# A change to a kernel

A Trainium2 kernel in Tile for eight cores. Each change is traced through the code before it is run; then its result is given, and at the end why.

## The inputs

From the reference program:

~~~python
kernel_name = 'mk_adj_resnorm_d2_adj_r2_01cb90'
~~~

The reference program's inputs, by name, type and shape, before any split over the cores:

~~~text
x: bfloat16 [128, 128, 128]
adj: bfloat16 [128, 128]
L0_gnn_W1: bfloat16 [256, 128]
L0_gnn_b1: bfloat16 [256]
L0_gnn_g1: bfloat16 [256]
L0_gnn_be1: bfloat16 [256]
L0_gnn_W2: bfloat16 [128, 256]
L0_gnn_b2: bfloat16 [128]
L0_gnn_g2: bfloat16 [128]
L0_gnn_be2: bfloat16 [128]
L1_gnn_Wg0: bfloat16 [128, 128]
L1_gnn_bg0: bfloat16 [128]
L1_gnn_Wg1: bfloat16 [128, 128]
L1_gnn_bg1: bfloat16 [128]
L1_gnn_Wih: bfloat16 [4, 512, 128]
L1_gnn_Whh: bfloat16 [4, 512, 128]
L1_gnn_bih: bfloat16 [4, 512]
L1_gnn_bhh: bfloat16 [4, 512]
~~~

## The kernel

This version passes the check below.

~~~python
from concourse import mybir
BF = mybir.dt.bfloat16
F32 = mybir.dt.float32
ACT = mybir.ActivationFunctionType
ALU = mybir.AluOpType
AX = mybir.AxisListType
GROUPS = [list(range(8))]
EPS = 1e-5
NB = 16
NS = 4
GB = NB // NS
ROWS = 16384.0
GATE = {"i": 0, "o": 3, "f": 1, "g": 2}
SIGNAL = 110.0
LEAD = 5000.0
GRAIN = 60.0
def input_shard_spec():
    return {"x": (("core_a", "core_b", "hbm"), None, None)}
def kernel(tc, ins, outs):
    nc = tc.nc
    out = outs[0]
    pe, dve, act, pool = nc.tensor, nc.vector, nc.scalar, nc.gpsimd
    def mm(o, l, r, start, stop=True):
        pe.matmul(o, l, r, start=start, stop=stop, skip_group_check=True)
    with (
        tc.sbuf_pool(name="const", bufs=1) as cp,
        tc.sbuf_pool(name="work", bufs=2) as wp,
        tc.psum_pool(name="psg", bufs=8) as psg,
    ):
        def bank(n=512, dt=F32):
            return psg.tile([128, 512 if dt == F32 else 1024], dt, name="g")[:, 0:n]
        act.preload_act_table_set("sigmoid_and_others")
        adjn = cp.tile([128, 128], BF, name="adjn")
        nc.sync.dma_start(out=adjn[:], in_=ins["adj"][:, :])
        x = cp.tile([128, NB, 128], BF, name="x")
        for i in range(4):
            eng = nc.scalar if i % 2 == 0 else nc.sync
            eng.dma_start(out=x[:, 4 * i:4 * i + 4, :], in_=ins["x"][4 * i:4 * i + 4].rearrange("b n d -> n b d"))
        w1n = cp.tile([128, 2, 128], BF, name="w1n")
        nc.scalar.dma_start(out=w1n[:], in_=ins["L0_gnn_W1"].rearrange("(c p) d -> p c d", p=128))
        w2n = cp.tile([128, 256], BF, name="w2n")
        nc.sync.dma_start(out=w2n[:], in_=ins["L0_gnn_W2"][:, :])
        wihn = cp.tile([128, 4, 4, 128], BF, name="wihn")
        nc.sync.dma_start(out=wihn[:], in_=ins["L1_gnn_Wih"].rearrange("s (p r) h -> p s r h", r=4))
        vec = cp.tile([6, 128], BF, name="vec")
        nc.sync.dma_start(out=vec[0:2, :], in_=ins["L0_gnn_g1"].rearrange("(c p) -> c p", p=128))
        nc.sync.dma_start(out=vec[2:4, :], in_=ins["L0_gnn_be1"].rearrange("(c p) -> c p", p=128))
        nc.sync.dma_start(out=vec[4:5, :], in_=ins["L0_gnn_g2"].rearrange("(c p) -> c p", p=128))
        nc.sync.dma_start(out=vec[5:6, :], in_=ins["L0_gnn_be2"].rearrange("(c p) -> c p", p=128))
        whhn = cp.tile([128, 3, 4, 128], BF, name="whhn")
        nc.sync.dma_start(out=whhn[:], in_=ins["L1_gnn_Whh"][1:4].rearrange("s (p r) h -> p s r h", r=4))
        wg = cp.tile([128, 2, 128], BF, name="wg")
        nc.sync.dma_start(out=wg[:, 0, :], in_=ins["L1_gnn_Wg0"][:, :])
        nc.sync.dma_start(out=wg[:, 1, :], in_=ins["L1_gnn_Wg1"][:, :])
        bvec = cp.tile([32, 128], BF, name="bvec")
        bias2 = cp.tile([128, 16, 128], BF, name="bias2")
        bgb = cp.tile([128, 2, 128], BF, name="bgb")
        ones = cp.tile([128, 512], BF, name="ones")
        idf = cp.tile([128, 128], F32, name="idf")
        dve.memset(idf[:], 0.0)
        dve.memset(ones[:], 1.0)
        pool.affine_select(out=idf[:], in_=idf[:], compare_op=ALU.not_equal, fill=1.0, base=0, pattern=[[-1, 128]], channel_multiplier=1)
        wps = bank()
        for _ in range(4):
            mm(wps[:], ones[:, 0:128], ones[:], True)
        idx = cp.tile([128, 129], BF, name="idx")
        dve.memset(idx[:, 128:129], 1.0)
        mhalf = cp.tile([128, 16], F32, name="mhalf")
        dve.memset(mhalf[:], -0.5)
        onec = cp.tile([128, 1], F32, name="onec")
        dve.memset(onec[:], 1.0)
        yr = cp.tile([128, NB, 132], BF, name="yr")
        dve.memset(yr[:, :, 128:129], 1.0)
        dve.memset(bias2[:], 0.0)
        for row, src in enumerate(("L1_gnn_bih", "L1_gnn_bhh")):
            nc.sync.dma_start(out=bvec[16 * row:16 * row + 16, :], in_=ins[src].rearrange("s (g p) -> (s g) p", p=128))
            nc.sync.dma_start(out=bias2[row:row + 1], in_=ins[src].rearrange("s (g p) -> (s g) p", p=128).unsqueeze(0))
        for i, src in enumerate(("L1_gnn_bg0", "L1_gnn_bg1")):
            nc.sync.dma_start(out=bgb[:, i, :], in_=ins[src].rearrange("(o p) -> o p", o=1).to_broadcast([128, 128]))
        dve.tensor_copy(idx[:, 0:128], idf[:])
        idb = idx[:, 0:128]
        noti = cp.tile([128, 128], F32, name="noti")
        dve.tensor_scalar(noti[:], idf[:], -1.0, 1.0, op0=ALU.mult, op1=ALU.add)
        ap = bank(129)
        mm(ap[:], adjn[:], idx[:], True)
        for _ in range(4):
            mm(wps[:], adjn[:], ones[:], True)
        junk = cp.tile([128, 128], F32, name="junk")
        dg = cp.tile([128, 2], F32, name="dg")
        dve.scalar_tensor_tensor(junk[:], adjn[:], 1.0, noti[:], ALU.mult, ALU.mult, accum_out=dg[:, 0:1])
        dve.scalar_tensor_tensor(dg[:, 1:2], ap[:, 128:129], 1.0, dg[:, 0:1], ALU.add, ALU.add)
        dinv = cp.tile([128, 1], F32, name="dinv")
        pool.tensor_tensor(dinv[:], dg[:, 1:2], mhalf[:, 0:1], ALU.pow)
        ant = cp.tile([128, 128], F32, name="ant")
        dve.tensor_tensor(ant[:], ap[:, 0:128], idf[:], ALU.add)
        bT = cp.tile([128, 128], BF, name="bT")
        dve.tensor_scalar(bT[:], ant[:], dinv[:], None, op0=ALU.mult)
        adi = cp.tile([128, 256], BF, name="adi")
        dve.tensor_copy(adi[:, 0:128], ap[:, 0:128])
        dve.tensor_copy(adi[:, 128:256], idf[:])
        adjT = adi[:, 0:128]
        for k in range(4):
            ps = bank()
            mm(ps, bT[:], x[:, 4 * k:4 * k + 4, :], True)
            o = yr[:, 4 * k:4 * k + 4, 0:128]
            src = ps.rearrange("p (b d) -> p b d", d=128)
            if k % 2 == 0:
                act.activation(o, src, ACT.Copy, scale=dinv[:, 0:1])
            else:
                dve.tensor_scalar(o, src, dinv[:], None, op0=ALU.mult)
        ps = bank(256, BF)
        for c in range(2):
            pe.transpose(ps[:, 128 * c:128 * c + 128], w1n[:, c, :], idb)
        w1t = cp.tile([128, 256], BF, name="w1t")
        act.copy(w1t[:], ps)
        gp = bank(129)
        for b in range(NB):
            mm(gp, yr[:, b, 0:128], yr[:, b, 0:129], b == 0, b == NB - 1)
        gh = cp.tile([128, 129], BF, name="gh")
        dve.tensor_copy(gh[:], gp)
        gl = cp.tile([128, 129], BF, name="gl")
        dve.tensor_tensor(gl[:], gp, gh[:], ALU.subtract)
        tp = bank(258)
        for i, part in enumerate((gh, gl)):
            for c in range(2):
                mm(tp[:, 129 * c:129 * c + 129], w1t[:, 128 * c:128 * c + 128], part[:], i == 0 and c == 0, i == 1)
        st1 = cp.tile([128, 6], F32, name="st1")
        ysum = tp.rearrange("p (c d) -> p c d", c=2)[:, :, 128]
        dve.tensor_scalar(st1[:, 0:2], ysum, 1.0 / ROWS, None, op0=ALU.mult)
        dve.tensor_scalar(st1[:, 2:4], ysum, -1.0 / ROWS, None, op0=ALU.mult)
        for c in range(2):
            dve.scalar_tensor_tensor(junk[:], tp[:, 129 * c:129 * c + 128], 1.0 / ROWS, w1n[:, c, :], ALU.mult, ALU.mult,
                                     accum_out=st1[:, 4 + c:5 + c])
        ev1 = cp.tile([128, 9, 6], F32, name="ev1")
        ev2 = cp.tile([128, 9, 3], F32, name="ev2")
        for ev, n in ((ev1, 2), (ev2, 1)):
            dve.memset(ev[:, 8, 0:2 * n], 0.0)
            dve.memset(ev[:, 8, 2 * n:3 * n], EPS)
        ev3 = [cp.tile([128, 8, 384], BF, name="ev3_%d" % g) for g in range(NS)]
        ev4 = [cp.tile([128, 8, 128], BF, name="ev4_%d" % g) for g in range(NS)]
        with tc.collective(replica_groups=GROUPS, shared_outs=[ev1[:, 0:8], ev2[:, 0:8]] + [e[:] for e in ev3 + ev4], sems=2 + 2 * NS) as cc:
            def bcast(dst, src, k):
                inc = cc.remote_dma_broadcast_einops(dst[:, 0:8], src[:], remote_sem=cc.sems[k], repeat="R p f -> S p R f")
                cc.wait_inc(cc.sems[k], inc, acquire=[dst[:, 0:8]])
            bcast(ev1, st1, 0)
            yT = cp.tile([128, NB, 128], BF, name="yT")
            for i in range(4):
                ps = bank(512, BF)
                for b in range(4):
                    pe.transpose(ps[:, 128 * b:128 * b + 128], yr[:, 4 * i + b, 0:128], idb)
                (act.copy if i % 2 == 0 else dve.tensor_copy)(
                    yT[:, 4 * i:4 * i + 4, :], ps.rearrange("p (b n) -> p b n", n=128))
            ps = bank(6, BF)
            pe.transpose(ps[:], vec[:], idb[0:6, 0:6])
            vc = cp.tile([128, 6], F32, name="vc")
            act.copy(vc[:], ps[:])
            ps = bank(256, BF)
            for c in range(2):
                pe.transpose(ps[:, 128 * c:128 * c + 128], w2n[:, 128 * c:128 * c + 128], idb)
            w2t = cp.tile([128, 2, 128], BF, name="w2t")
            dve.tensor_copy(w2t[:], ps[:].rearrange("p (c o) -> p c o", c=2))
            def bn_coeffs(ev, n, gam, bet, nm):
                s = cp.tile([128, 3 * n], F32, name=nm + "s")
                dve.tensor_reduce(s[:], ev[:].rearrange("p r f -> p f r"), AX.X, ALU.add)
                var = cp.tile([128, n], F32, name=nm + "v")
                for c in range(n):
                    dve.scalar_tensor_tensor(var[:, c:c + 1], s[:, c:c + 1], s[:, n + c:n + c + 1],
                                             s[:, 2 * n + c:2 * n + c + 1], ALU.mult, ALU.add)
                rstd = cp.tile([128, n], F32, name=nm + "r")
                pool.tensor_tensor(rstd[:], var[:], mhalf[:, 0:n], ALU.pow)
                sc = cp.tile([128, n], F32, name=nm + "sc")
                dve.tensor_tensor(sc[:], rstd[:], gam, ALU.mult)
                sh = cp.tile([128, n], F32, name=nm + "sh")
                for c in range(n):
                    dve.scalar_tensor_tensor(sh[:, c:c + 1], sc[:, c:c + 1], s[:, n + c:n + c + 1], bet[:, c:c + 1],
                                             ALU.mult, ALU.add)
                return sc, sh
            hT = cp.tile([128, 2, 2048], BF, name="hT")
            bst = cp.tile([128, 4, 6], F32, name="bst")
            yTf = yT[:].rearrange("p b n -> p (b n)")
            pk = {}
            def w1y(k, c):
                pk[k, c] = bank()
                mm(pk[k, c], w1t[:, 128 * c:128 * c + 128], yTf[:, 512 * k:512 * k + 512], True)
            for kc in range(6):
                w1y(kc // 2, kc % 2)
            wihT = cp.tile([128, 4, 512], BF, name="wihT")
            whhT = cp.tile([128, 4, 512], BF, name="whhT")
            def lstm_weight(dst, src, s, so):
                ps = bank(512, BF)
                for r in range(4):
                    pe.transpose(ps[:, 128 * r:128 * r + 128], src[:, s - so, r, :], idb)
                act.copy(dst[:, s, :].rearrange("h (p r) -> h r p", r=4), ps.rearrange("h (r p) -> h r p", r=4))
            for s in range(3):
                lstm_weight(wihT, wihn, s, 0)
            s1, t1 = bn_coeffs(ev1, 2, vc[:, 0:2], vc[:, 2:4], "b1")
            on_dve = {(0, 1), (1, 1)}
            for k in range(4):
                for c in range(2):
                    if k == 3:
                        w1y(k, c)
                    ps = pk[k, c]
                    o = hT[:, c, 512 * k:512 * k + 512]
                    if (k, c) in on_dve:
                        tmp = wp.tile([128, 512], BF, name="rl")
                        dve.tensor_scalar(tmp[:], ps, s1[:, c:c + 1], t1[:, c:c + 1], op0=ALU.mult, op1=ALU.add)
                        dve.tensor_scalar(o, tmp[:], 0.0, None, op0=ALU.max)
                    else:
                        act.activation(o, ps, ACT.Relu, bias=t1[:, c:c + 1], scale=s1[:, c:c + 1])
                po = bank()
                for c in range(2):
                    mm(po, w2t[:, c, :], hT[:, c, 512 * k:512 * k + 512], c == 0, c == 1)
                dve.bn_stats(bst[:, k, :], po)
            mv = cp.tile([128, 2], F32, name="mv")
            dve.bn_aggr(mv[:], bst[:].rearrange("p k s -> p (k s)"))
            st2 = cp.tile([128, 3], F32, name="st2")
            mm2 = cp.tile([128, 1], F32, name="mm2")
            dve.scalar_tensor_tensor(mm2[:], mv[:, 0:1], mv[:, 0:1], mv[:, 1:2], ALU.mult, ALU.add)
            dve.tensor_scalar(st2[:, 0:1], mv[:, 0:1], 0.125, None, op0=ALU.mult)
            dve.tensor_scalar(st2[:, 1:2], mv[:, 0:1], -0.125, None, op0=ALU.mult)
            dve.tensor_scalar(st2[:, 2:3], mm2[:], 0.125, None, op0=ALU.mult)
            bcast(ev2, st2, 1)
            cen = cp.tile([128, 128], BF, name="cen")
            dve.tensor_scalar(cen[:], idf[:], 1.0 / 128, None, op0=ALU.subtract)
            lstm_weight(wihT, wihn, 3, 0)
            for s in range(1, 4):
                lstm_weight(whhT, whhn, s, 1)
            ps = bank(32, BF)
            pe.transpose(ps, bvec[:], idb[0:32, 0:32])
            bv = cp.tile([128, 32], F32, name="bv")
            act.copy(bv[:], ps)
            bsum = cp.tile([128, 16], F32, name="bsum")
            pool.tensor_tensor(bsum[:], bv[:, 0:16], bv[:, 16:32], ALU.add)
            xT = cp.tile([128, NB, 128], BF, name="xT")
            for i in range(4):
                ps = bank(512, BF)
                for b in range(4):
                    pe.transpose(ps[:, 128 * b:128 * b + 128], x[:, 4 * i + b, :], idb)
                (act.copy if i % 2 else dve.tensor_copy)(
                    xT[:, 4 * i:4 * i + 4, :], ps.rearrange("p (b n) -> p b n", n=128))
            ccw = cp.tile([128, 256], BF, name="ccw")
            dve.tensor_copy(ccw[:, 0:128], cen[:])
            ps = bank(128)
            mm(ps[:], cen[:], wg[:, 0, :], True)
            dve.tensor_copy(ccw[:, 128:256], ps[:])
            s2, t2 = bn_coeffs(ev2, 1, vc[:, 4:5], vc[:, 5:6], "b2")
            w2s = cp.tile([128, 256], BF, name="w2s")
            dve.tensor_scalar(w2s[:], w2n[:], s2[:], None, op0=ALU.mult)
            mz = cp.tile([128, 2, 256], BF, name="mz")
            for c in range(2):
                ps = bank(256)
                mm(ps, w2s[:, 128 * c:128 * c + 128], ccw[:], True)
                (dve.tensor_copy if c else act.copy)(mz[:, c, :], ps)
            ops, last_write, readers = [], {}, {}
            def op(eng, reads, writes, fn, s):
                deps = set()
                for k in reads:
                    if k in last_write:
                        deps.add(last_write[k])
                for k in writes:
                    if k in last_write:
                        deps.add(last_write[k])
                    deps.update(readers.get(k, ()))
                n = len(ops)
                for k in writes:
                    last_write[k] = n
                    readers[k] = []
                for k in reads:
                    if k not in writes:
                        readers.setdefault(k, []).append(n)
                ops.append((eng, deps, fn, s))
            def t_pe(n):
                return 0.513 * n + 3
            def t_act(n, sbuf=False, extra=0):
                return 0.833 * n + (93 if sbuf else 50) + 93 * extra
            def t_dve(n, fast=False):
                return (0.52 if fast else 1.04) * n + 69
            def t_pow(n):
                return 345 + 160 * n
            def tile(shape, name, dt=BF):
                return wp.tile(shape, dt, name=name, bufs=1)
            ov = out.rearrange("b n d -> (b n d)").rearrange("(R g p r d) -> g p R r d", R=8, g=NS, p=128, r=4)
            adj2 = adjT.unsqueeze(1).to_broadcast([128, 2, 128])
            def emit_mm(o, l, r, start, stop=True):
                return lambda e: mm(o, l, r, start, stop)
            def emit_copy(o, a):
                return lambda e: act.copy(o, a) if e == "act" else dve.tensor_copy(o, a)
            def emit_relu(o, a):
                return lambda e: act.activation(o, a, ACT.Relu) if e == "act" else dve.tensor_scalar(o, a, 0.0, None, op0=ALU.max)
            def emit_act(o, a, func, **kw):
                return lambda e: act.activation(o, a, func, **kw)
            def emit_tt(o, a, b, f):
                return lambda e: (pool if e == "pool" else dve).tensor_tensor(o, a, b, f)
            def either(n):
                return {"act": t_act(n), "dve": t_dve(n)}
            def one_set(s):
                k = lambda name: (name, s)
                P = [psg.tile([128, 512], F32, name="g") for _ in range(2)]
                B = [("bank", s, 0), ("bank", s, 1)]
                xt2 = tile([128, 4, 128], "xt2_%d" % s)
                ss = tile([128, 4], "ss%d" % s, F32)
                sq = tile([128, 128], "sq%d" % s)
                zs = tile([128, 4, 256], "zs%d" % s)
                ar = tile([128, 4, 128], "ar%d" % s)
                ir = tile([128, 4, 128], "ir%d" % s)
                var = tile([128, 4], "var%d" % s, F32)
                rstd = tile([128, 4], "rstd%d" % s, F32)
                h1 = tile([128, 4, 128], "h1_%d" % s)
                g1 = tile([128, 4, 128], "g1_%d" % s)
                hc = tile([128, 4, 128], "hc%d" % s)
                op({"dve": 263}, [], [k("xt2")],
                   lambda e: dve.tensor_scalar(xt2[:], xT[:, 4 * s:4 * s + 4, :], t2[:], None, op0=ALU.add), s)
                for i in range(2):
                    for q in (2 * i, 2 * i + 1):
                        b = GB * s + q
                        o = P[i][:, 256 * (q % 2):256 * (q % 2) + 256]
                        op({"pe": t_pe(256)}, [k("xt2")], [B[i]], emit_mm(o, xt2[:, q, :], ccw[:], q % 2 == 0, False), s)
                        for c in range(2):
                            op({"pe": t_pe(256)}, [], [B[i]],
                               emit_mm(o, hT[:, c, 128 * b:128 * b + 128], mz[:, c, :], False, c == 1), s)
                    pr = slice(2 * i, 2 * i + 2)
                    for q in (2 * i, 2 * i + 1):
                        op({"act": t_act(128, extra=1)}, [B[i]], [k("ss%d" % q)],
                           emit_act(sq[:], P[i][:, 256 * (q % 2):256 * (q % 2) + 128], ACT.Square, accum_out=ss[:, q:q + 1]), s)
                    op(either(512), [B[i]], [k("zs%d" % i)], emit_copy(zs[:, pr, :], P[i][:].rearrange("p (b n) -> p b n", n=256)), s)
                    op({"dve": 72}, [k("ss%d" % (2 * i)), k("ss%d" % (2 * i + 1))], [k("var%d" % i)],
                       lambda e, pr=pr: dve.tensor_scalar(var[:, pr], ss[:, pr], 1.0 / 128, EPS, op0=ALU.mult, op1=ALU.add), s)
                    op({"pool": t_pow(2)}, [k("var%d" % i)], [k("rstd%d" % i)],
                       emit_tt(rstd[:, pr], var[:, pr], mhalf[:, 0:2], ALU.pow), s)
                    for q in (2 * i, 2 * i + 1):
                        op({"dve": 130}, [k("rstd%d" % i)], [k("ar%d" % q)],
                           lambda e, q=q: dve.tensor_scalar(ar[:, q, :], adjT, rstd[:, q:q + 1], None, op0=ALU.mult), s)
                acc = [P[i][:, 0:256].rearrange("p (b n) -> p b n", n=128) for i in range(2)]
                for i in range(2):
                    pr = slice(2 * i, 2 * i + 2)
                    op({"pe": t_pe(256)}, [], [B[i]], emit_mm(P[i][:, 0:256], bgb[:, 0, :], adj2, True, False), s)
                    for q in (2 * i, 2 * i + 1):
                        op({"pe": t_pe(128)}, [k("zs%d" % i), k("ar%d" % q)], [B[i]],
                           emit_mm(acc[i][:, q - 2 * i, :], zs[:, q, 128:256], ar[:, q, :], False, True), s)
                    op(either(256), [B[i]], [k("h1%d" % i)], emit_relu(h1[:, pr, :], acc[i]), s)
                    for q in (2 * i, 2 * i + 1):
                        op({"pe": t_pe(128)}, [k("h1%d" % i)], [B[i]],
                           emit_mm(acc[i][:, q - 2 * i, :], h1[:, q, :], wg[:, 1, :], q == 2 * i), s)
                    op(either(256), [B[i]], [k("g1%d" % i)], emit_copy(g1[:, pr, :], acc[i]), s)
                    op({"pe": t_pe(256)}, [], [B[i]], emit_mm(P[i][:, 0:256], bgb[:, 1, :], adj2, True, False), s)
                    for q in (2 * i, 2 * i + 1):
                        op({"pe": t_pe(128)}, [k("g1%d" % i)], [B[i]], emit_mm(acc[i][:, q - 2 * i, :], g1[:, q, :], adjT, False, True), s)
                    op(either(256), [B[i]], [k("hc%d" % i)], emit_relu(hc[:, pr, :], acc[i]), s)
                for q in range(4):
                    op({"pool": 450}, [k("rstd%d" % (q // 2))], [k("ir%d" % q)],
                       lambda e, q=q: pool.tensor_scalar(ir[:, q, :], idb, rstd[:, q:q + 1], None, op0=ALU.mult), s)
                H = [k("hc0"), k("hc1")]
                gates = [tile([128, 4, 256], "ga%d_%d" % (s, i)) for i in range(2)]
                cs = [tile([128, 256], "c%d_%d" % (s, i)) for i in range(2)]
                hs = [tile([128, 256], "h%d_%d" % (s, i)) for i in range(2)]
                th, fc, ig = (tile([128, 256], "%s%d" % (nm, s)) for nm in ("th", "fc", "ig"))
                w1 = {nm: tile([128, 512], "w1%s%d" % (nm, s)) for nm in "igoct"}
                hf = hc[:].rearrange("p b n -> p (b n)")
                for nm, i in (("i", 0), ("g", 1), ("o", 0)):
                    blk = GATE[nm]
                    op({"pe": t_pe(512)}, H, [B[i]], emit_mm(P[i][:], wihT[:, 0, 128 * blk:128 * blk + 128], hf, True), s)
                    op({"act": t_act(512, extra=1)}, [B[i]], [k("w1" + nm)],
                       emit_act(w1[nm][:], P[i][:], ACT.Tanh if nm == "g" else ACT.Sigmoid, bias=bsum[:, blk:blk + 1]), s)
                op({"dve": t_dve(512, True)}, [k("w1i"), k("w1g")], [k("w1c")], emit_tt(w1["c"][:], w1["i"][:], w1["g"][:], ALU.mult), s)
                op({"act": t_act(512, True)}, [k("w1c")], [k("w1t")], emit_act(w1["t"][:], w1["c"][:], ACT.Tanh), s)
                op({"dve": t_dve(512, True)}, [k("w1o"), k("w1t")], H, emit_tt(hf, w1["o"][:], w1["t"][:], ALU.mult), s)
                def step(p, j):
                    nw = 128 // p
                    n = 4 * nw
                    win = hc[:, :, 0:nw * p].rearrange("h b (k j) -> h b k j", j=p)
                    if p == 2:
                        pos = {"i": (0, 0), "o": (0, n), "g": (1, 0), "f": (1, n)}
                    else:
                        pos = {"i": (0, 0), "o": (0, n), "f": (0, 2 * n), "g": (1, 0) if p == 3 else (0, 3 * n)}
                    names = "iog" if j == 0 else "iofg"
                    at = {nm: P[pos[nm][0]][:, pos[nm][1]:pos[nm][1] + n] for nm in names}
                    wt = {nm: slice(128 * GATE[nm], 128 * GATE[nm] + 128) for nm in names}
                    seen = set()
                    for nm in names:
                        bk = pos[nm][0]
                        op({"pe": t_pe(n)}, [], [B[bk]], emit_mm(at[nm], bias2[:, 4 * (p - 1) + GATE[nm], :], ones[:, 0:n], bk not in seen, False), s)
                        seen.add(bk)
                    for nm in names:
                        op({"pe": t_pe(n)}, H, [B[pos[nm][0]]],
                           emit_mm(at[nm].rearrange("h (b k) -> h b k", b=4), wihT[:, p - 1, wt[nm]], win[:, :, :, j], False, j == 0), s)
                    g, c, h = gates[j % 2], cs[j % 2], hs[j % 2]
                    gk, ck, hk = "ga%d" % (j % 2), "c%d" % (j % 2), "h%d" % (j % 2)
                    c0, ck0, h0, hk0 = cs[1 - j % 2], "c%d" % (1 - j % 2), hs[1 - j % 2], "h%d" % (1 - j % 2)
                    if j:
                        for nm in names:
                            op({"pe": t_pe(n)}, [k(hk0)], [B[pos[nm][0]]], emit_mm(at[nm], whhT[:, p - 1, wt[nm]], h0[:, 0:n], False, True), s)
                    ns = 3 if j and p > 2 else 2
                    op({"act": t_act(ns * n)}, [B[0]], [k(gk + "s")],
                       emit_act(g[:, 0:ns, 0:n], P[0][:, 0:ns * n].rearrange("h (s n) -> h s n", s=ns), ACT.Sigmoid), s)
                    fk = gk + "s"
                    if j and p == 2:
                        fk = gk + "f"
                        op({"act": t_act(n)}, [B[1]], [k(fk)], emit_act(g[:, 2, 0:n], at["f"], ACT.Sigmoid), s)
                    op({"act": t_act(n)}, [B[pos["g"][0]]], [k(gk + "g")], emit_act(g[:, 3, 0:n], at["g"], ACT.Tanh), s)
                    if j == 0:
                        op({"dve": t_dve(n, True)}, [k(gk + "s"), k(gk + "g")], [k(ck)], emit_tt(c[:, 0:n], g[:, 0, 0:n], g[:, 3, 0:n], ALU.mult), s)
                    else:
                        op({"dve": t_dve(n, True)}, [k(fk), k(ck0)], [k("fc")], emit_tt(fc[:, 0:n], g[:, 2, 0:n], c0[:, 0:n], ALU.mult), s)
                        op({"dve": t_dve(n, True)}, [k(gk + "s"), k(gk + "g")], [k("ig")], emit_tt(ig[:, 0:n], g[:, 0, 0:n], g[:, 3, 0:n], ALU.mult), s)
                        op({"dve": t_dve(n, True)}, [k("ig"), k("fc")], [k(ck)], emit_tt(c[:, 0:n], ig[:, 0:n], fc[:, 0:n], ALU.add), s)
                    op({"act": t_act(n, True)}, [k(ck)], [k("th")], emit_act(th[:, 0:n], c[:, 0:n], ACT.Tanh), s)
                    if j == p - 1:
                        op({"dve": t_dve(n)}, [k(gk + "s"), k("th")], H,
                           emit_tt(win[:, :, :, j], g[:, 1, 0:n].rearrange("h (b k) -> h b k", b=4),
                                   th[:, 0:n].rearrange("h (b k) -> h b k", b=4), ALU.mult), s)
                    else:
                        op({"dve": t_dve(n, True)}, [k(gk + "s"), k("th")], [k(hk)], emit_tt(h[:, 0:n], g[:, 1, 0:n], th[:, 0:n], ALU.mult), s)
                x1T = tile([128, 512], "x1T%d" % s)
                hcf = hc[:].rearrange("h b (k r) -> h (b k) r", r=4)
                x1f = x1T[:].rearrange("h (k r) -> h k r", r=4)
                def back(rs, ev, sem, nm):
                    n = len(rs)
                    pf = P[1][:, 0:128 * n]
                    part = [pf[:, 128 * a:128 * a + 128] for a in range(n)]
                    for a, r in enumerate(rs):
                        op({"pe": t_pe(128)}, [k("x1T")], [B[1]], emit_mm(part[a], x1f[:, :, r], cen[:], a == 0, False), s)
                    for a, r in enumerate(rs):
                        op({"pe": t_pe(128)}, H, [B[1]], emit_mm(part[a], hcf[:, :, r], cen[:], False, True), s)
                    ssb = tile([128, n], "b%ss%d" % (nm, s), F32)
                    sqb = tile([128, 128], "b%sq%d" % (nm, s))
                    vb = tile([128, n], "b%sv%d" % (nm, s), F32)
                    rb = tile([128, n], "b%sr%d" % (nm, s), F32)
                    ob = tile([128, 128 * n], "b%so%d" % (nm, s))
                    bs = tile([128, n, 6], "b%sb%d" % (nm, s), F32)
                    mv = tile([128, n, 2], "b%sm%d" % (nm, s), F32)
                    if n == 1:
                        op({"act": t_act(128, extra=1)}, [B[1]], [k(nm + "s")], emit_act(sqb[:], pf, ACT.Square, accum_out=ssb[:]), s)
                        op({"dve": 70}, [k(nm + "s")], [k(nm + "v")],
                           lambda e: dve.tensor_scalar(vb[:], ssb[:], 1.0 / 128, EPS, op0=ALU.mult, op1=ALU.add), s)
                    else:
                        for a in range(n):
                            op({"dve": 198}, [B[1]], [k(nm + "b%d" % a)], lambda e, a=a: dve.bn_stats(bs[:, a, :], part[a]), s)
                        for a in range(n):
                            op({"dve": 75}, [k(nm + "b%d" % a)], [k(nm + "m%d" % a)], lambda e, a=a: dve.bn_aggr(mv[:, a, :], bs[:, a, :]), s)
                        op({"dve": 70}, [k(nm + "m%d" % a) for a in range(n)], [k(nm + "v")],
                           lambda e: dve.tensor_scalar(vb[:], mv[:, :, 1], EPS, None, op0=ALU.add), s)
                    op({"pool": t_pow(n)}, [k(nm + "v")], [k(nm + "r")], emit_tt(rb[:], vb[:], mhalf[:, 0:n], ALU.pow), s)
                    for a in range(n):
                        def norm(e, a=a):
                            o = ob[:, 128 * a:128 * a + 128]
                            if e == "act":
                                act.activation(o, part[a], ACT.Copy, scale=rb[:, a:a + 1])
                            else:
                                dve.tensor_scalar(o, part[a], rb[:, a:a + 1], None, op0=ALU.mult)
                        op({"act": t_act(128, extra=1), "dve": t_dve(128)}, [k(nm + "r"), B[1]], [k(nm + "o%d" % a)], norm, s)
                    def send(e):
                        bcast(ev, ob, sem)
                        nc.sync.dma_start(out=ov[s][:, :, rs[0]:rs[-1] + 1, :], in_=ev[:].rearrange("p R (r d) -> p R r d", d=128))
                    op({"pool": 60}, [k(nm + "o%d" % a) for a in range(n)], [k(nm + "sent")], send, s)
                for p in (2, 3):
                    for j in range(p):
                        step(p, j)
                for q in range(4):
                    op({"pe": t_pe(128)}, [k("zs%d" % (q // 2)), k("ir%d" % q)], [B[1]],
                       emit_mm(P[1][:, 128 * q:128 * q + 128], zs[:, q, 0:128], ir[:, q, :], q == 0), s)
                op(either(512), [B[1]], [k("x1T")], emit_copy(x1T[:], P[1][:]), s)
                step(4, 0)
                back((0, 1, 2), ev3[s], 2 + s, "e")
                for j in range(1, 4):
                    step(4, j)
                back((3,), ev4[s], 2 + NS + s, "f")
            for s in range(NS):
                one_set(s)
            tail = [0.0] * len(ops)
            users = [[] for _ in ops]
            for i, o in enumerate(ops):
                for d in o[1]:
                    users[d].append(i)
            for i in reversed(range(len(ops))):
                tail[i] = min(ops[i][0].values()) + max((tail[u] + SIGNAL for u in users[i]), default=0.0)
            prio = [tail[i] + LEAD * (NS - 1 - o[3]) for i, o in enumerate(ops)]
            free = dict.fromkeys(("pe", "act", "dve", "pool"), 0.0)
            end, where = [None] * len(ops), [None] * len(ops)
            left = [len(o[1]) for o in ops]
            ready = {i for i in range(len(ops)) if not left[i]}
            order = []
            while ready:
                best = None
                for i in ready:
                    eng, deps, fn, s = ops[i]
                    for e, t in eng.items():
                        at = max([free[e]] + [end[d] + (0 if where[d] == e == "pe" else SIGNAL) for d in deps])
                        if best is None or (at // GRAIN, -prio[i], at + t) < best[0]:
                            best = ((at // GRAIN, -prio[i], at + t), i, e, at, t)
                _, i, e, at, t = best
                ready.remove(i)
                free[e] = end[i] = at + t
                where[i] = e
                order.append((at, len(order), i, e))
                for u in users[i]:
                    left[u] -= 1
                    if not left[u]:
                        ready.add(u)
            with tc.manual_schedule():
                for _, _, i, e in order:
                    ops[i][2](e)
~~~

## The check

Each version is built for the chip and then run in the instruction-level simulator with its race detector on. The run must end, and the outputs must be finite and agree with the reference within bounds. A version can fail by a data race, a semaphore race, a deadlock, NaN or inf, wrong values, a read of memory that it has not written, or a refusal by the build. The simulator fills memory that was never written with NaN and refuses most reads of bytes that still belong to an earlier tile. Tile gives a tile its slot at its first write; tiles of one tag take their slots in the order in which the code first writes them, while other ready work may be reordered; a deadlock over slots is found when the kernel is built.

## Change 1, to the kernel above

~~~diff
--- before.py
+++ after.py
@@ -1,4 +1,5 @@
 from concourse import mybir
+from concourse.libnrt import PhysicalAddress, get_dma_mask_from_physical, logical_to_physical_core_id
 BF = mybir.dt.bfloat16
 F32 = mybir.dt.float32
 ACT = mybir.ActivationFunctionType
@@ -142,6 +143,17 @@
             def bcast(dst, src, k):
                 inc = cc.remote_dma_broadcast_einops(dst[:, 0:8], src[:], remote_sem=cc.sems[k], repeat="R p f -> S p R f")
                 cc.wait_inc(cc.sems[k], inc, acquire=[dst[:, 0:8]])
+            def store(o, ev, src, k):
+                for arm in tc.SwitchCoreId([mybir.EngineType.Pool, mybir.EngineType.SP], n=128):
+                    rank = arm.logical % 8
+                    phys = [logical_to_physical_core_id(arm.logical - rank + r) for r in range(8)]
+                    root = PhysicalAddress.from_phys(phys[0])
+                    masks = [get_dma_mask_from_physical(p, phys[0]) for p in phys]
+                    cc.remote_dma(ev[:, rank, :], src[:], remote_sem=cc.sems[k], pid=root.pnc, routing_id=root.rid,
+                                  dma_engine_mask=masks[rank])
+                    if rank == 0:
+                        cc.wait_inc(cc.sems[k], sum(bin(m).count("1") for m in masks), acquire=[ev[:]])
+                        nc.sync.dma_start(out=o, in_=ev[:].rearrange("p R (r d) -> p R r d", d=128))
             bcast(ev1, st1, 0)
             yT = cp.tile([128, NB, 128], BF, name="yT")
             for i in range(4):
@@ -449,8 +461,7 @@
                                 dve.tensor_scalar(o, part[a], rb[:, a:a + 1], None, op0=ALU.mult)
                         op({"act": t_act(128, extra=1), "dve": t_dve(128)}, [k(nm + "r"), B[1]], [k(nm + "o%d" % a)], norm, s)
                     def send(e):
-                        bcast(ev, ob, sem)
-                        nc.sync.dma_start(out=ov[s][:, :, rs[0]:rs[-1] + 1, :], in_=ev[:].rearrange("p R (r d) -> p R r d", d=128))
+                        store(ov[s][:, :, rs[0]:rs[-1] + 1, :], ev, ob, sem)
                     op({"pool": 60}, [k(nm + "o%d" % a) for a in range(n)], [k(nm + "sent")], send, s)
                 for p in (2, 3):
                     for j in range(p):
~~~

### Trace

1. The diff by hunk.
   - Hunk 1 imports three names from `concourse.libnrt`: `PhysicalAddress`, `get_dma_mask_from_physical`, `logical_to_physical_core_id`.
   - Hunk 2 adds `store(o, ev, src, k)` inside the collective. It is a switch over core ids on Pool and SP with `n=128`. It touches `ev[:, rank, :]`, `cc.sems[k]`, and `o` in DRAM on rank 0 only.
   - Hunk 3 replaces the `bcast` plus output DMA in `send` by `store`. The two statistics broadcasts on `cc.sems[0]` and `cc.sems[1]` stay. No PSUM bank, tile or tag changes.

2. Calls and shapes. `send` runs twice per set, for s = 0..3, so eight times.
   - `back((0, 1, 2), ev3[s], 2 + s, "e")`: `ob` is [128, 384], `ev3[s]` is [128, 8, 384], and `ev[:, rank, :]` is [128, 384].
   - `back((3,), ev4[s], 2 + NS + s, "f")`: `ob` is [128, 128] and the slice is [128, 128].
   - Semaphore indices run over 2..5 and 6..9. `sems=2 + 2 * NS` gives 10, so the last index, 9, exists. No index is used twice.

3. Arm arithmetic.
   - Logical 0: rank 0, and `phys` covers logical 0..7.
   - Logical 5: rank 5, `arm.logical - rank + r` again covers 0..7, and the root is `phys[0]`.
   - Logical 127: rank 7, covering 120..127, with logical 120 as root.
   - `masks[rank]` is the mask from that core to the root, so sender r uses `masks[r]`. On eight cores only arms 0..7 are taken; the others are only built.

4. Do eight senders write overlapping bytes in the root's `ev`? Rank r writes `ev[:, r, :]`, which is columns 384r to 384r+383 in `ev3`: 0..383 for rank 0, 1152..1535 for rank 3, 2688..3071 for rank 7. They are disjoint and cover all 3072 columns. The `ev4` slices tile 1024 columns in the same way. Each `ev` buffer receives one round only, so no later round can overwrite a buffer that is still being read.

5. Does the root's wait count what is sent? The wait is for `sum(bin(m).count("1") for m in masks)`, all eight masks including the root's own. The Trainium skill's DMA page says that each participating engine posts its own +1 after its data, and that only the full count shows that everything landed. If `remote_dma` posts one increment per engine in its mask, the sum is exactly the total and no subset can meet it. The body of `remote_dma` is not printed, so the increment per mask bit cannot be confirmed from these lines. The popcount is at least formed from the very masks that the senders pass.

6. Could a different increment meet that wait? Semaphore k is written only by the round that uses index k. The broadcasts use 0 and 1, while the stores use 2..9 once each. On ranks 1..7 these semaphores get no increment, because the target is `root.pnc`, and those cores have no wait on them. An early sender may increment before the root reaches its wait, but the wait is for the full total, so early arrivals only count toward it.

7. Is there a cycle? Ranks 1..7 wait for no data from the root in `store`. They send and go on. Rank 0 sends its own share before `cc.wait_inc`, so it does not wait on its own later instruction. All cores issue the eight stores in the same computed order: `order` is a pure Python result and the same for each core. A sender needs only `ob`, computed locally after the second statistics exchange, which still runs on all cores. No circular wait appears.

8. Is the output DMA on rank 0 ordered after the remote writes? `cc.wait_inc(..., acquire=[ev[:]])` stands before `nc.sync.dma_start(out=o, in_=ev[:]...)`. The acquire names the whole of `ev`, so the read by SP depends on it. The rearrange `p R (r d) -> p R r d` gives [128, 8, 3, 128] or [128, 8, 1, 128], which matches the slice of `ov[s]`. The partition stays in dim 0 of the SBUF side, which is the access rule on the DMA page.

9. Is `src` safe? `ob` comes from `tile(..., bufs=1)` with a name that carries both `nm` and `s`, for example `beo0`, so no later tile reuses the slot. The norm operations write it before `send`, through the keys `nm + "o%d"`. The read by `remote_dma` in each arm is an access that Tile tracks.

10. Engines and memory. `SwitchCoreId` is given Pool and SP. The store is on `nc.sync`, hence SP; which engine issues `remote_dma` and runs the wait is not printed. Source and destination are both SBUF and both bf16, so there is no cast. No transposing DMA is in the kernel, so the hang between crossbar transposes and remote writes does not arise. Whether the builder accepts a core switch inside `tc.manual_schedule()` is also not printed.

11. What goes with the removed block? Formerly every core received all eight shards and stored the full output: `ov` has `R=8`. Now `if rank == 0:` leaves `out` unwritten on ranks 1..7. Does anything read it there? The kernel does not. If the check compares each core's copy, seven copies stay NaN. If it takes the full tensor from the first core, rank 0's stores cover s = 0..3, r = 0..3 and R = 0..7 completely. No printed line says which copies are compared.

12. Weighing. The data path closes: disjoint slices, separate semaphores, a full-count wait, and an acquire before the store. Two things remain open: the unwritten `out` on seven cores, which would give NaN if those copies count, and the unseen behaviour of the core switch and the mask count. Neither is shown to fail by a printed line. The riskiest new access is rank 0's read of `ev`, closed by `acquire=[ev[:]]` on the summed count. The forecast is a narrow pass, with NaN in the outputs of other cores as the main alternative.

Verdict before the run: it passes the check (chance of passing: 54 in 100).

### Result

The version passed the check.

## Why change 1 passed

A near version read memory that it had not written, or went out of bounds:

~~~text
concourse.bass_interp.WorkerFailure: Worker process crashed during simulation: 2 (exit code 1), 3 (exit code 1), 4 (exit code 1), 5 (exit code 1), 6 (exit code 1), 7 (exit code 1), 8 (exit code 1)
Worker 2 raised RuntimeError: Attempt to read data for sbuf tensor ev3_0_233 (id: 36) accessed memory that's uninitialized
(The other workers' errors are in this exception's `raised`, and on stderr.)
~~~

From that version to this one:

~~~diff
--- before.py
+++ after.py
@@ -144,14 +144,15 @@
                 inc = cc.remote_dma_broadcast_einops(dst[:, 0:8], src[:], remote_sem=cc.sems[k], repeat="R p f -> S p R f")
                 cc.wait_inc(cc.sems[k], inc, acquire=[dst[:, 0:8]])
-            def gather(dst, src, k):
-                for arm in tc.SwitchCoreId([mybir.EngineType.Pool], n=128):
+            def store(o, ev, src, k):
+                for arm in tc.SwitchCoreId([mybir.EngineType.Pool, mybir.EngineType.SP], n=128):
                     rank = arm.logical % 8
                     phys = [logical_to_physical_core_id(arm.logical - rank + r) for r in range(8)]
                     root = PhysicalAddress.from_phys(phys[0])
                     masks = [get_dma_mask_from_physical(p, phys[0]) for p in phys]
-                    cc.remote_dma(dst[:, rank, :], src[:], remote_sem=cc.sems[k], pid=root.pnc, routing_id=root.rid,
+                    cc.remote_dma(ev[:, rank, :], src[:], remote_sem=cc.sems[k], pid=root.pnc, routing_id=root.rid,
                                   dma_engine_mask=masks[rank])
                     if rank == 0:
-                        cc.wait_inc(cc.sems[k], sum(bin(m).count("1") for m in masks), acquire=[dst[:]])
+                        cc.wait_inc(cc.sems[k], sum(bin(m).count("1") for m in masks), acquire=[ev[:]])
+                        nc.sync.dma_start(out=o, in_=ev[:].rearrange("p R (r d) -> p R r d", d=128))
             bcast(ev1, st1, 0)
             yT = cp.tile([128, NB, 128], BF, name="yT")
@@ -461,6 +462,5 @@
                         op({"act": t_act(128, extra=1), "dve": t_dve(128)}, [k(nm + "r"), B[1]], [k(nm + "o%d" % a)], norm, s)
                     def send(e):
-                        gather(ev, ob, sem)
-                        nc.sync.dma_start(out=ov[s][:, :, rs[0]:rs[-1] + 1, :], in_=ev[:].rearrange("p R (r d) -> p R r d", d=128))
+                        store(ov[s][:, :, rs[0]:rs[-1] + 1, :], ev, ob, sem)
                     op({"pool": 60}, [k(nm + "o%d" % a) for a in range(n)], [k(nm + "sent")], send, s)
                 for p in (2, 3):
~~~

Only the root's `ev3`/`ev4` receive data: every arm calls `cc.remote_dma(ev[:, rank, :], ..., pid=root.pnc, ...)`, so on ranks 1 to 7 those buffers are never written. The place that could break most easily is therefore the output DMA, which reads all of `ev[:]`.

The near version issued that DMA in `send`, after `gather` and outside the arms, so every core ran it. Its message fits: seven workers, 2 to 8, raised, and worker 2 read `ev3_0` uninitialized. Worker 1 is not in the list; it is likely rank 0, whose eight slices are filled.

Here the DMA stands under `if rank == 0:`, and SP is added to `tc.SwitchCoreId([mybir.EngineType.Pool, mybir.EngineType.SP], n=128)`, the engine that `nc.sync` issues from. No other core reads `ev`.

On the root, `cc.wait_inc` itself executes nothing by default; `acquire=[ev[:]]` makes the later DMA wait for the summed mask count. The deciding rule comes from the code and the message: an SBUF buffer written only on the root may be read by a DMA only on the root. Before this edit, `bcast` filled all eight slices on every core, which is what protected the unconditional DMA in the kernel at the top. A run on the chip: not run.

The trace in hindsight. Step 8 carried the forecast: the DMA on rank 0 follows `acquire=[ev[:]]`. Step 11 saw `if rank == 0:` only as a doubt about `out`. Neither said that ranks 1 to 7 hold unwritten `ev`; step 12 named only the root's read.

Step 6 is false in "these semaphores get no increment": no remote one arrives, but the join pads the other arms up to the root's total. Its "those cores have no wait on them" is false too, because the end of the kernel waits for every announced count on every core. Steps 6, 7 and 10 treat `cc.wait_inc` as a wait that rank 0 reaches and an engine runs; by default it executes nothing.

The pass settles step 11's doubt: unwritten `out` on seven cores does not fail this check. It also settles that the core switch builds within `tc.manual_schedule()` and that the mask count is met, which steps 5 and 10 left to lines not printed.

To carry over. When an all-core broadcast becomes a gather to one root, check that every read of the gathered buffer, the output DMA included, stands inside the root's arm and that its engine is among those switched.
